# A change to a kernel

A Trainium2 kernel in Tile for eight cores. Each change is traced through the code before it is run; then its result is given, and at the end why.

## The inputs

From the reference program:

~~~python
kernel_name = 'mk_decoder_postln_d1_seqx_r8_7f6edc'
~~~

The reference program's inputs, by name, type and shape, before any split over the cores:

~~~text
x: bfloat16 [8, 256, 128]
ctx_1024: bfloat16 [8, 512, 128]
L0_attn_W_DKV: bfloat16 [128, 32]
L0_attn_W_UK: bfloat16 [32, 128]
L0_attn_W_UV: bfloat16 [32, 128]
L0_attn_W_UQ: bfloat16 [128, 128]
L0_attn_W_O: bfloat16 [128, 128]
L0_xattn_w_q: bfloat16 [128, 128]
L0_xattn_w_k: bfloat16 [128, 128]
L0_xattn_w_v: bfloat16 [128, 128]
L0_xattn_w_o: bfloat16 [128, 128]
L0_ffn_Wg: bfloat16 [128, 8]
L0_ffn_W1: bfloat16 [8, 128, 256]
L0_ffn_W2: bfloat16 [8, 256, 128]
~~~

## The kernel

This version passes the check below.

~~~python
import concourse.bass as bass
import concourse.tile as tile
from concourse import mybir
F32 = mybir.dt.float32
BF = mybir.dt.bfloat16
F16 = mybir.dt.float16
FR = mybir.dt.float32r
ACT = mybir.ActivationFunctionType
OP = mybir.AluOpType
EN = mybir.EngineType
AX = mybir.AxisListType
NH, HD, D, T, TK = 16, 8, 128, 256, 512
NE, HID = 8, 256
SCALE = HD ** -0.5
def input_shard_spec():
    return {
        "x": (("core_a", "core_b", "hbm"), None, None),
        "ctx_1024": (("core_a", "core_b", "hbm"), None, None),
    }
def kernel(tc, ins, outs):
    nc = tc.nc
    x, ctx = ins["x"], ins["ctx_1024"]
    out = outs[0]
    with (
        tc.sbuf_pool(name="const", bufs=1) as cp,
        tc.sbuf_pool(name="work", bufs=2) as wp,
        tc.sbuf_pool(name="pbuf", bufs=4) as pp,
        tc.psum_pool(name="ps_s", bufs=2) as ps_s,
        tc.psum_pool(name="ps_v", bufs=1) as ps_v,
        tc.psum_pool(name="ps_m", bufs=3) as ps_m,
    ):
        def misc(dt=F32):
            return ps_m.tile([128, 512], dt, name="m")
        x3 = cp.tile([128, 2, D], BF, name="x3")
        with tc.manual_schedule(engines={EN.PE, EN.Activation, EN.DVE, EN.Pool}):
            body(tc, nc, ins, x, ctx, x3, cp, wp, pp, ps_s, ps_v, misc)
        every = cp.tile([128, 8, 2, D], BF, name="every")
        with tc.collective(replica_groups=[list(range(8))], shared_outs=[every[:]], sems=1) as cc:
            (recv,) = cc.sems
            n = cc.remote_dma_broadcast_einops(every[:].rearrange("p r t d -> p r (t d)"),
                                               x3[:].rearrange("p t d -> p (t d)"), remote_sem=recv,
                                               repeat="R p f -> S p R f")
            cc.wait_inc(recv, n, acquire=[every[:]])
        nc.sync.dma_start(out=out[:, :, :].rearrange("r (t p) d -> p r t d", p=128), in_=every[:])
def body(tc, nc, ins, x, ctx, x3, cp, wp, pp, ps_s, ps_v, misc):
    def load(q, name, src, shape):
        t = cp.tile(shape, BF, name=name)
        q.dma_start(out=t[:], in_=src)
        return t
    def twice(nm):
        return ins[nm][:, :].unsqueeze(0).broadcast_to([2, 32, 128])
    q_ = nc.sync
    xs = load(q_, "xs", x[0].rearrange("(t p) d -> p t d", p=128), [128, 2, D])
    wdkv = load(q_, "wdkv", ins["L0_attn_W_DKV"][:, :], [128, 32])
    wuq = load(q_, "wuq", ins["L0_attn_W_UQ"][:, :], [128, 128])
    wuk = load(q_, "wuk", twice("L0_attn_W_UK"), [64, 128])
    wuv = load(q_, "wuv", twice("L0_attn_W_UV"), [64, 128])
    cs = load(q_, "cs", ctx[0].rearrange("(t p) d -> p t d", p=128), [128, 4, D])
    raw = {}
    for nm in ("w_k", "w_v", "w_q"):
        raw[nm] = load(q_, "raw_" + nm, ins["L0_xattn_" + nm][:, :], [128, 128])
    wo1 = load(q_, "wo1", ins["L0_attn_W_O"][:, :], [128, 128])
    raw["w_o"] = load(q_, "raw_w_o", ins["L0_xattn_w_o"][:, :], [128, 128])
    wg = load(q_, "wg", ins["L0_ffn_Wg"][:, :], [128, NE])
    w1 = load(q_, "w1", ins["L0_ffn_W1"].rearrange("e d h -> d e h"), [128, NE, HID])
    w2 = load(q_, "w2", ins["L0_ffn_W2"].rearrange("e (c p) d -> p e c d", p=128), [128, NE, 2, D])
    ones = cp.tile([128, 128], BF, name="ones")
    nc.vector.memset(ones[:], 1.0)
    hot = ps_v.tile([128, 512], F32, name="pv")
    def heat(n):
        for _ in range(n):
            nc.tensor.matmul(hot[:, 0:128], lhsT=ones[:], rhs=ones[:], start=True, stop=True)
    heat(18)
    dummy = cp.tile([128, 1], F32, name="dummy")
    nc.scalar.activation(dummy[:], ones[:, 0:1], ACT.Exp)
    ident = cp.tile([128, 128], BF, name="ident")
    nc.gpsimd.affine_select(out=ident[:], in_=ones[:, 0:128], pattern=[[-1, 128]], base=0,
                            channel_multiplier=1, compare_op=OP.is_equal, fill=0.0)
    maskn = cp.tile([128, 4, 128], BF, name="maskn")
    nc.vector.memset(maskn[:], 0.0)
    nc.gpsimd.affine_select(out=maskn[:], in_=maskn[:], pattern=[[0, 4], [1, 128]], base=0,
                            channel_multiplier=-1, compare_op=OP.is_ge, fill=-1e30)
    nhalf = cp.tile([128, 1], F32, name="nhalf")
    nc.vector.memset(nhalf[:], -0.5)
    mc = cp.tile([64, 1], F32, name="mc")
    nc.vector.memset(mc[0:32], 0.0)
    nc.vector.memset(mc[32:64], -1.0)
    va1 = cp.tile([128, 2, NH, 32], FR, name="va1")
    onef = cp.tile([128, 1], F32, name="onef")
    nc.vector.memset(onef[:], 1.0)
    zeros = cp.tile([128, 1], BF, name="zeros")
    nc.vector.memset(zeros[:], 0.0)
    mq = cp.tile([128, 1], F32, name="mq")
    mk = cp.tile([128, 1], F32, name="mk")
    idv = ident[:].rearrange("p (g a b d) -> p g a b d", g=4, a=2, b=2)
    nc.vector.tensor_reduce(mq[:], idv[:, :, :, 1], axis=AX.XYZ, op=OP.add, negate=True)
    nc.vector.tensor_reduce(mk[:], idv[:, :, 1].rearrange("p g b d -> p g (b d)"), axis=AX.XY, op=OP.add, negate=True)
    k2 = cp.tile([128, TK], F16, name="k2")
    va2 = cp.tile([128, 4, NH, 9], F16, name="va2")
    q2 = [cp.tile([128, 4, 512], F16, name=f"q2_{t}") for t in range(2)]
    qs = [cp.tile([128, 512], F16, name=f"qs_{t}") for t in range(2)]
    wq4 = cp.tile([128, 4, 128], F16, name="wq4")
    wd2 = cp.tile([128, 2, 32], BF, name="wd2")
    nc.vector.tensor_copy(wd2[:], wdkv[:].unsqueeze(1).broadcast_to([128, 2, 32]))
    xT = cp.tile([128, T], BF, name="xT")
    pt = misc(BF)
    for t in range(2):
        nc.tensor.transpose(pt[:, t * 128:(t + 1) * 128], xs[:, t, :], ident[:])
    nc.vector.tensor_copy(xT[:], pt[:, 0:T])
    def quad(eng, w, name):
        n = w.shape[0]
        wx = cp.tile([n, 512], BF, name=name)
        eng.tensor_copy(wx[:].rearrange("p (h r d) -> p h r d", h=16, r=4),
                        w[:].rearrange("p (h d) -> p h d", d=8).unsqueeze(2).broadcast_to([n, 16, 4, 8]))
        return wx
    wuqx = quad(nc.vector, wuq, "wuqx")
    wukx = quad(nc.gpsimd, wuk, "wukx")
    def split(ps, dst, m, name):
        hi = wp.tile(list(ps.shape), F16, name="hi" + name)
        nc.scalar.copy(hi[:], ps)
        nc.vector.scalar_tensor_tensor(dst, hi[:], m, ps, op0=OP.mult, op1=OP.add)
    ch = cp.tile([64, T], F16, name="ch")
    q1 = cp.tile([128, 2, 512], F16, name="q1")
    k1 = cp.tile([128, 2, 512], F16, name="k1")
    def proj(dst, w, src):
        for s in range(4):
            nc.tensor.matmul(dst[:, s * 128:(s + 1) * 128], lhsT=w[:, s * 128:(s + 1) * 128], rhs=src, start=True, stop=True)
    def s_tile():
        return ps_s.tile([128, 2, 512], F32, name="s")
    def mask_mm(ps):
        for b in range(2):
            nc.tensor.matmul(ps[:, b], lhsT=ident[:], rhs=maskn[:].rearrange("p s q -> p (s q)"),
                             start=True, stop=False, skip_group_check=True)
    v, p = nc.vector, nc.gpsimd
    tok = [slice(0, 128), slice(128, 256)]
    def hi(ps, name):
        t = wp.tile(list(ps.shape), F16, name="hi" + name)
        nc.scalar.copy(t[:], ps)
        return t
    def lo(dst, t, m, ps):
        nc.vector.scalar_tensor_tensor(dst, t[:], m, ps, op0=OP.mult, op1=OP.add)
    pc = misc()
    wd2f = wd2[:].rearrange("p r c -> p (r c)")
    for t in tok:
        nc.tensor.matmul(pc[0:64, t], lhsT=wd2f, rhs=xT[:, t], start=True, stop=True)
    hc = hi(pc[0:64, tok[0]], "c")
    lo(ch[:, tok[0]], hc, mc[:], pc[0:64, tok[0]])
    pq0 = misc()
    proj(pq0, wuqx, xT[:, tok[0]])
    hq = hi(pq0[:], "q")
    lo(q1[:, 0], hq, mq[:], pq0[:])
    hc = hi(pc[0:64, tok[1]], "c")
    lo(ch[:, tok[1]], hc, mc[:], pc[0:64, tok[1]])
    heat(3)
    pk0 = misc()
    proj(pk0, wukx, ch[:, tok[0]])
    hk = hi(pk0[:], "k")
    lo(k1[:, 0], hk, mk[:], pk0[:])
    sm = [s_tile(), s_tile()]
    mask_mm(sm[0])
    pq1 = misc()
    proj(pq1, wuqx, xT[:, tok[1]])
    hq = hi(pq1[:], "q")
    def setup_rest():
        mask_mm(sm[1])
        lo(q1[:, 1], hq, mq[:], pq1[:])
        yield
        pk1 = misc()
        proj(pk1, wukx, ch[:, tok[1]])
        hk = hi(pk1[:], "k")
        pv_ = misc()
        for t in range(2):
            nc.tensor.matmul(pv_[:, t * 128:(t + 1) * 128], lhsT=ch[:, t * 128:(t + 1) * 128], rhs=wuv[:],
                             start=True, stop=True)
        nc.vector.tensor_copy(va1[:, :, :, 0:8], pv_[:, 0:256].rearrange("p (t h d) -> p t h d", t=2, h=NH))
        lo(k1[:, 1], hk, mk[:], pk1[:])
        yield
    p.tensor_copy(va1[:].rearrange("p t h d -> p (t h d)"), zeros[:].broadcast_to([128, 1024]))
    p.tensor_copy(va1[:, :, :, 8], ones[:, 0:32].rearrange("p (t h) -> p t h", t=2))
    identr = cp.tile([128, 128], FR, name="identr")
    identf = cp.tile([128, 128], F32, name="identf")
    p.tensor_copy(identf[:], ident[:])
    p.tensor_copy(identr[:], ident[:])
    p.memset(wq4[:], 0.0)
    p.memset(va2[:], 1.0)
    for t in range(2):
        p.memset(q2[t][:], 0.0)
    def self_unit(t, kt, half):
        def S():
            ps = sm[half] if t == 0 else s_tile()
            for sl in range(4):
                for b in range(2):
                    g = 2 * half + b
                    nc.tensor.matmul(ps[:, b, sl * 128:(sl + 1) * 128],
                                     lhsT=k1[32 * g:32 * g + 32, kt, sl * 128:(sl + 1) * 128],
                                     rhs=q1[32 * g:32 * g + 32, t, sl * 128:(sl + 1) * 128],
                                     start=t == 1, stop=True, skip_group_check=True)
            return ps
        return dict(S=S, dt=FR, kt=kt, half=half, mask=(t == kt and t == 1), cross=False, flat=t == 0)
    def cross_unit(t, kt, half, rows=False):
        def S():
            ps = s_tile()
            for b in range(2):
                j = 2 * half + b
                if rows:
                    nc.tensor.matmul(ps[:, b], lhsT=k2[32 * j:32 * j + 32, kt * 128:(kt + 1) * 128],
                                     rhs=qs[t][32 * j:32 * j + 32, :], start=True, stop=True)
                else:
                    nc.tensor.matmul(ps[:, b], lhsT=k2[:, kt * 128:(kt + 1) * 128], rhs=q2[t][:, j],
                                     start=True, stop=True)
            return ps
        return dict(S=S, dt=BF, kt=kt, half=half, mask=False, cross=True)
    class Attn:
        def __init__(self, units):
            self.units, self.pv, self.ns, self.np, self.ne = units, None, 0, 0, 0
            self.ps, self.pt = {}, {}
        def S(self):
            self.ps[self.ns] = self.units[self.ns]["S"]()
            self.ns += 1
        def E(self):
            i = self.ne
            self.ne += 1
            u = self.units[i]
            pt = pp.tile([128, 8, 128], u["dt"], name="pt")
            nc.scalar.activation(pt[:].rearrange("p h q -> p (h q)"), self.ps.pop(i)[:].rearrange("p b f -> p (b f)"),
                                 ACT.Exp, scale=SCALE)
            self.pt[i] = pt
        def M(self):
            for i, pt in self.pt.items():
                if self.units[i]["mask"]:
                    self.units[i]["mask"] = False
                    nc.gpsimd.affine_select(out=pt[:], in_=pt[:], pattern=[[0, 8], [1, 128]], base=0,
                                            channel_multiplier=-1, compare_op=OP.is_ge, fill=0.0)
        def PV(self):
            i = self.np
            self.np += 1
            u = self.units[i]
            pt = self.pt.pop(i)
            first, last = i == 0, i == len(self.units) - 1
            if u["cross"]:
                if first:
                    self.pv = ps_v.tile([128, NH, 9], F32, name="pv")
                for j in range(8):
                    h = 8 * u["half"] + j
                    nc.tensor.matmul(self.pv[:, h], lhsT=pt[:, j], rhs=va2[:, u["kt"], h],
                                     start=first and j == 0, stop=last, skip_group_check=True)
                return
            if u["flat"]:
                if first:
                    self.pv = ps_v.tile([128, NH, 10], F32, name="pv")
                for b in range(2):
                    for sl in range(4):
                        h = 4 * sl + u["half"] * 2 + b
                        nc.tensor.matmul(self.pv[:, h], lhsT=pt[:, 4 * b + sl], rhs=va1[:, u["kt"], h, 0:10],
                                         start=first and b == 0 and sl == 0, stop=last, skip_group_check=True)
                return
            if first:
                self.pv = ps_v.tile([128, 512], F32, name="pv")
            for b in range(2):
                g = u["half"] * 2 + b
                for sl in range(4):
                    nc.tensor.matmul(self.pv[32 * sl:32 * sl + 32, g * 128:(g + 1) * 128],
                                     lhsT=va1[:, u["kt"], 4 * sl + g], rhs=pt[:, 4 * b + sl],
                                     start=first and b == 0, stop=last, skip_group_check=True)
    def layer_norm(y, dst):
        st = wp.tile([128, 6], F32, name="st")
        nc.vector.bn_stats(st[:], y)
        mv = wp.tile([128, 2], F32, name="mv")
        nc.vector.bn_aggr(mv[:], st[:])
        ve = wp.tile([128, 1], F32, name="ve")
        nc.vector.tensor_scalar(ve[:], mv[:, 1:2], 1e-5, None, op0=OP.add)
        rs = wp.tile([128, 1], F32, name="rs")
        nc.gpsimd.tensor_tensor(rs[:], ve[:], nhalf[:], op=OP.pow)
        nc.vector.tensor_scalar(dst, y, mv[:, 0:1], rs[:], op0=OP.subtract, op1=OP.mult)
    woT = cp.tile([128, 128], FR, name="woT")
    wgf = cp.tile([128, NE], F32, name="wgf")
    x1f = cp.tile([128, 2, D], F32, name="x1f")
    x2f = cp.tile([128, 2, D], F32, name="x2f")
    wo1r = cp.tile([128, 128], FR, name="wo1r")
    rcs = cp.tile([128, 4, 4, 4], F32, name="rcs")
    def norm_out(num, den, wo, py, dst, gi):
        rc = rcs[:, gi]
        nc.vector.reciprocal(rc, den)
        ct = wp.tile([128, 4, 4, 8], FR, name="ct")
        nc.vector.tensor_tensor(ct[:], num, rc.unsqueeze(3).broadcast_to([128, 4, 4, 8]), op=OP.mult)
        yield
        pt = misc(FR)
        nc.tensor.transpose(pt[:, 0:128], ct[:].rearrange("p s g d -> p (s g d)"), identr[:])
        ctT = wp.tile([128, 128], FR, name="ctT")
        nc.vector.tensor_copy(ctT[:], pt[:, 0:128])
        yield
        nc.tensor.matmul(py[:, 0:128], lhsT=ctT[:], rhs=wo, start=False, stop=True)
        layer_norm(py[:, 0:128], dst)
        yield
        yield
    def flat_out(at, t, dst):
        py = misc()
        nc.tensor.matmul(py[:, 0:128], lhsT=ident[:], rhs=xs[:, t], start=True, stop=False)
        pv = at.pv[:].rearrange("p (s g) d -> p s g d", g=4)
        yield from norm_out(pv[:, :, :, 0:8], pv[:, :, :, 8], wo1r[:], py, dst, t)
    def self_out(at, t, dst):
        un = wp.tile([128, 512], FR, name="un")
        nc.vector.tensor_copy(un[:], at.pv[:])
        yield
        py = misc()
        nc.tensor.matmul(py[:, 0:128], lhsT=ident[:], rhs=xs[:, t], start=True, stop=False)
        pu = misc(FR)
        for i in range(4):
            nc.tensor.transpose(pu[:, i * 128:(i + 1) * 128], un[:, i * 128:(i + 1) * 128], identr[:])
        puv = pu[:].rearrange("p (g s r) -> p s g r", g=4, s=4)
        yield from norm_out(puv[:, :, :, 0:8], puv[:, :, :, 8], wo1r[:], py, dst, t)
    def attn_out(at, t, wo, res, idn, dst):
        py = misc()
        nc.tensor.matmul(py[:, 0:128], lhsT=idn, rhs=res, start=True, stop=False)
        pv = at.pv[:].rearrange("p (s g) d -> p s g d", g=4)
        yield from norm_out(pv[:, :, :, 0:8], pv[:, :, :, 8], wo, py, dst, 2 + t)
    def cross_q(t):
        pt = misc()
        nc.tensor.transpose(pt[:, 0:128], x1f[:, t], identf[:])
        x1T = wp.tile([128, 128], F16, name="x1T")
        nc.vector.tensor_copy(x1T[:], pt[:, 0:128])
        yield
        pq = misc()
        for s in range(4):
            nc.tensor.matmul(pq[:, s * 128:(s + 1) * 128], lhsT=wq4[:, s], rhs=x1T[:], start=True, stop=True)
        (nc.scalar.copy if t == 0 else nc.vector.tensor_copy)(qs[t][:], pq[:])
        yield
        for j in range(4):
            nc.vector.tensor_copy(q2[t][32 * j:32 * j + 32, j, :], qs[t][32 * j:32 * j + 32, :])
        yield
    cxT = cp.tile([128, TK], BF, name="cxT")
    wkv = cp.tile([128, 2, 128], BF, name="wkv")
    def cross_setup():
        nc.gpsimd.tensor_copy(wo1r[:], wo1[:])
        pt = misc(BF)
        for t in range(4):
            nc.tensor.transpose(pt[:, t * 128:(t + 1) * 128], cs[:, t, :], ident[:])
        nc.vector.tensor_copy(cxT[:], pt[:])
        yield
        pw = misc(BF)
        for i, nm in enumerate(("w_k", "w_v", "w_q", "w_o")):
            nc.tensor.transpose(pw[:, i * 128:(i + 1) * 128], raw[nm][:], ident[:])
        nc.vector.tensor_copy(wkv[:].rearrange("p a b -> p (a b)"), pw[:, 0:256])
        nc.vector.tensor_copy(woT[:], pw[:, 384:512])
        for i in range(4):
            nc.vector.tensor_copy(wq4[:, i].rearrange("p (j i d) -> p j i d", j=4, i=4)[:, :, i],
                                  pw[:, 256:384].rearrange("p (j i d) -> p j i d", j=4, i=4)[:, :, i])
        yield
        pk = misc()
        nc.tensor.matmul(pk[:], lhsT=wkv[:, 0], rhs=cxT[:], start=True, stop=True)
        nc.vector.tensor_copy(k2[:], pk[:])
        yield
        pv = misc()
        for t in range(4):
            nc.tensor.matmul(pv[:, t * 128:(t + 1) * 128], lhsT=cxT[:, t * 128:(t + 1) * 128], rhs=wkv[:, 1],
                             start=True, stop=True)
        nc.vector.tensor_copy(va2[:, :, :, 0:8], pv[:].rearrange("p (t h d) -> p t h d", t=4, h=NH))
        yield
    top2 = cp.tile([128, 8], F32, name="top2")
    class Moe:
        def __init__(self, t):
            self.t = t
            self.x2T = wp.tile([128, 128], F16, name="x2T")
            self.x2Tf = wp.tile([128, 128], F32, name="x2Tf")
            self.h2 = wp.tile([128, NE, 2, 128], BF, name="h2")
            self.u = wp.tile([128, NE, 2, 128], BF, name="u")
            self.ys = wp.tile([128, NE, 128], BF, name="ys")
            self.ce = wp.tile([128, NE], F32, name="ce")
        def xT(self, pts):
            for pt in pts:
                nc.tensor.transpose(pt[:, 0:128], x2f[:, self.t], identf[:])
            if len(pts) == 2:
                nc.scalar.copy(self.x2T[:], pts[0][:, 0:128])
            else:
                nc.vector.tensor_copy(self.x2T[:], pts[0][:, 0:128])
            nc.vector.tensor_copy(self.x2Tf[:], pts[-1][:, 0:128])
        def gate1(self):
            pl = misc()
            nc.tensor.matmul(pl[:, 0:NE], lhsT=self.x2Tf[:], rhs=wgf[:], start=True, stop=True)
            self.lg = wp.tile([128, NE], F32, name="lg")
            nc.vector.tensor_copy(self.lg[:], pl[:, 0:NE])
            top = wp.tile([128, 8], F32, name="top")
            nc.vector.max(top[:], self.lg[:])
            self.nm = wp.tile([128, 1], F32, name="nm")
            nc.vector.tensor_scalar(self.nm[:], top[:, 0:1], -1.0, None, op0=OP.mult)
            nc.vector.tensor_copy(top2[:, 0:2], top[:, 0:2])
            self.rep = wp.tile([128, 8], F32, name="rep")
            nc.vector.match_replace(self.rep[:], top2[:], self.lg[:], 1e30)
        def gate2(self):
            self.ex = wp.tile([128, NE], F32, name="ex")
            self.z = wp.tile([128, 1], F32, name="z")
            nc.scalar.activation(self.ex[:], self.lg[:], ACT.Exp, bias=self.nm[:], accum_out=self.z[:])
        def gate3(self):
            em = wp.tile([128, NE], F32, name="em")
            s12 = wp.tile([128, 1], F32, name="s12")
            nc.vector.scalar_tensor_tensor(em[:], self.rep[:], 1e29, self.ex[:], op0=OP.is_gt, op1=OP.mult,
                                           accum_out=s12[:])
            den = wp.tile([128, 1], F32, name="den")
            nc.vector.scalar_tensor_tensor(den[:], self.z[:], 1e-8, s12[:], op0=OP.mult, op1=OP.add)
            rd = wp.tile([128, 1], F32, name="rd")
            nc.vector.reciprocal(rd[:], den[:])
            nc.vector.tensor_scalar(self.ce[:], em[:], rd[:], None, op0=OP.mult)
        def hid(self, j, ph):
            for e in range(2):
                for c in range(2):
                    nc.tensor.matmul(ph[:, (e * 2 + c) * 128:(e * 2 + c + 1) * 128],
                                     lhsT=w1[:, 2 * j + e, c * 128:(c + 1) * 128], rhs=self.x2T[:],
                                     start=True, stop=True)
        def view(self, x, j):
            return x[:, 2 * j:2 * j + 2].rearrange("p e c t -> p (e c t)")
        def relu(self, j, ph, act):
            if act:
                nc.scalar.activation(self.view(self.u, j), ph, ACT.Relu)
            else:
                nc.vector.tensor_scalar(self.view(self.u, j), ph, 0.0, None, op0=OP.max)
        def sq(self, j, eng):
            uv, hv = self.view(self.u, j), self.view(self.h2, j)
            if eng is nc.scalar:
                nc.scalar.activation(hv, uv, ACT.Square)
            else:
                eng.tensor_tensor(hv, uv, uv, op=OP.mult)
        def res(self):
            self.py = misc()
            nc.tensor.matmul(self.py[:, 0:128], lhsT=identf[:], rhs=x2f[:, self.t], start=True, stop=False,
                             skip_group_check=True)
        def w2(self, b, pe_):
            for e in range(4):
                for c in range(2):
                    nc.tensor.matmul(pe_[:, e * 128:(e + 1) * 128], lhsT=self.h2[:, 4 * b + e, c],
                                     rhs=w2[:, 4 * b + e, c], start=e == 0 and c == 0, stop=c == 1,
                                     skip_group_check=True)
        def scale(self, b, pe_, n):
            o = 4 * b
            if n:
                nc.vector.tensor_tensor(self.ys[:, o:o + n], pe_[:, 0:n * 128].rearrange("p (e d) -> p e d", e=n),
                                        self.ce[:, o:o + n].unsqueeze(2).broadcast_to([128, n, 128]), op=OP.mult)
            for e in range(n, 4):
                nc.scalar.activation(self.ys[:, o + e], pe_[:, e * 128:(e + 1) * 128], ACT.Copy,
                                     scale=self.ce[:, o + e:o + e + 1])
        def comb(self, b):
            for e in range(4):
                nc.tensor.matmul(self.py[:, 0:128], lhsT=ident[:], rhs=self.ys[:, 4 * b + e], start=False,
                                 stop=b == 1 and e == 3, skip_group_check=True)
        def again(self):
            self.xT([misc()])
            self.gate1()
            self.gate2()
            self.gate3()
            for j in range(4):
                ph = misc()
                self.hid(j, ph)
                self.relu(j, ph[:], False)
                self.sq(j, nc.vector)
        def fin(self):
            layer_norm(self.py[:, 0:128], x3[:, self.t])
    flag = cp.tile([1, 1], mybir.dt.int32, name="flag")
    def guard():
        r = rcs[:].rearrange("p a b c -> p (a b c)")
        cl = wp.tile([128, 64], F32, name="cl")
        nc.vector.tensor_scalar(cl[:], r, 1e-30, 1e25, op0=OP.max, op1=OP.min)
        cnt = wp.tile([128, 1], F32, name="cnt")
        nc.vector.scalar_tensor_tensor(cl[:], cl[:], 1.0, r, op0=OP.mult, op1=OP.is_equal, accum_out=cnt[:])
        yield
        pf = misc()
        nc.tensor.matmul(pf[0:1, 0:1], lhsT=cnt[:], rhs=onef[:], start=True, stop=True)
        nc.vector.tensor_scalar(flag[:], pf[0:1, 0:1], 1e9, None, op0=OP.is_lt)
        yield
    def exact():
        def sb(shape, name, dt=F32):
            return wp.tile(shape, dt, name="f_" + name)
        def attention(t, nk, qw, qsrc, kw, ksrc, vals, wo, idn, res, dst, causal):
            ctx_ = sb([128, 128], "ctx")
            with tc.For_i(0, 128, 8) as h:
                hs = bass.ds(h, 8)
                qwh = sb([qw.shape[0], 8], "qwh", qsrc.dtype)
                nc.vector.tensor_copy(qwh[:], qw[:, hs])
                kwh = sb([kw.shape[0], 8], "kwh", ksrc.dtype)
                nc.vector.tensor_copy(kwh[:], kw[:, hs])
                pp_ = misc()
                nc.tensor.matmul(pp_[0:8, 0:128], lhsT=qwh[:], rhs=qsrc, start=True, stop=True)
                qh = sb([8, 128], "qh")
                nc.vector.tensor_copy(qh[:], pp_[0:8, 0:128])
                pp_ = misc()
                nc.tensor.matmul(pp_[0:8, 0:nk], lhsT=kwh[:], rhs=ksrc, start=True, stop=True)
                kh = sb([8, 512], "kh")
                nc.vector.tensor_copy(kh[:, 0:nk], pp_[0:8, 0:nk])
                pp_ = misc()
                nc.tensor.matmul(pp_[:, 0:nk], lhsT=qh[:], rhs=kh[:, 0:nk], start=True, stop=True)
                sc = sb([128, 512], "sc")
                nc.vector.tensor_copy(sc[:, 0:nk], pp_[:, 0:nk])
                if causal:
                    nc.gpsimd.affine_select(out=sc[:, 0:nk], in_=sc[:, 0:nk], pattern=[[-1, nk]], base=128 * t,
                                            channel_multiplier=1, compare_op=OP.is_ge, fill=-3e38)
                mx = sb([128, 1], "mx")
                nc.vector.tensor_reduce(mx[:], sc[:, 0:nk], axis=AX.X, op=OP.max)
                nc.vector.tensor_scalar(sc[:, 0:nk], sc[:, 0:nk], mx[:], None, op0=OP.subtract)
                ex = sb([128, 512], "ex")
                ls = sb([128, 1], "ls")
                nc.scalar.activation(ex[:, 0:nk], sc[:, 0:nk], ACT.Exp, scale=SCALE, accum_out=ls[:])
                pp_ = misc()
                for c in range(nk // 128):
                    nc.tensor.transpose(pp_[:, c * 128:(c + 1) * 128], ex[:, c * 128:(c + 1) * 128], identf[:])
                et = sb([128, 512], "et")
                nc.vector.tensor_copy(et[:, 0:nk], pp_[:, 0:nk])
                pp_ = misc()
                for c in range(nk // 128):
                    nc.tensor.matmul(pp_[:, 0:8], lhsT=et[:, c * 128:(c + 1) * 128], rhs=vals[:, c, hs],
                                     start=c == 0, stop=c == nk // 128 - 1)
                nc.vector.reciprocal(ls[:], ls[:])
                nc.vector.tensor_scalar(ctx_[:, hs], pp_[:, 0:8], ls[:], None, op0=OP.mult)
            pp_ = misc()
            nc.tensor.transpose(pp_[:, 0:128], ctx_[:], identf[:])
            ctT = sb([128, 128], "ctT", FR)
            nc.vector.tensor_copy(ctT[:], pp_[:, 0:128])
            py = misc()
            nc.tensor.matmul(py[:, 0:128], lhsT=idn, rhs=res, start=True, stop=False)
            nc.tensor.matmul(py[:, 0:128], lhsT=ctT[:], rhs=wo, start=False, stop=True)
            layer_norm(py[:, 0:128], dst)
        pp_ = misc()
        nc.tensor.matmul(pp_[0:32, 0:T], lhsT=wdkv[:], rhs=xT[:], start=True, stop=True)
        cf = sb([32, T], "cf")
        nc.vector.tensor_copy(cf[:], pp_[0:32, 0:T])
        ukf = sb([32, 128], "ukf")
        nc.vector.tensor_copy(ukf[:], wuk[0:32])
        uvf = sb([32, 128], "uvf")
        nc.vector.tensor_copy(uvf[:], wuv[0:32])
        vals = sb([128, 4, 128], "vals")
        pp_ = misc()
        for c in range(2):
            nc.tensor.matmul(pp_[:, c * 128:(c + 1) * 128], lhsT=cf[:, c * 128:(c + 1) * 128], rhs=uvf[:],
                             start=True, stop=True)
        nc.vector.tensor_copy(vals[:, 0:2].rearrange("p c d -> p (c d)"), pp_[:, 0:T])
        for t in range(2):
            attention(t, T, wuq, xT[:, tok[t]], ukf, cf[:], vals, wo1r[:], ident[:], xs[:, t], x1f[:, t], True)
        wqf = sb([128, 128], "wqf")
        for i in range(4):
            nc.vector.tensor_copy(wqf[:].rearrange("p (j i d) -> p j i d", j=4, i=4)[:, :, i],
                                  wq4[:, i].rearrange("p (j i d) -> p j i d", j=4, i=4)[:, :, i])
        pp_ = misc()
        for c in range(4):
            nc.tensor.matmul(pp_[:, c * 128:(c + 1) * 128], lhsT=cxT[:, c * 128:(c + 1) * 128], rhs=wkv[:, 1],
                             start=True, stop=True)
        nc.vector.tensor_copy(vals[:].rearrange("p c d -> p (c d)"), pp_[:])
        for t in range(2):
            pp_ = misc()
            nc.tensor.transpose(pp_[:, 0:128], x1f[:, t], identf[:])
            xq = sb([128, 128], "xq")
            nc.vector.tensor_copy(xq[:], pp_[:, 0:128])
            attention(t, TK, wqf, xq[:], wkv[:, 0], cxT[:], vals, woT[:], identf[:], x1f[:, t], x2f[:, t], False)
    a0 = Attn([self_unit(0, 0, h) for h in range(2)])
    a1 = Attn([self_unit(1, kt, h) for kt in range(2) for h in range(2)])
    c0 = Attn([cross_unit(0, kt, h, kt == 0) for kt in range(4) for h in range(2)])
    c1 = Attn([cross_unit(1, kt, h) for kt in range(4) for h in range(2)])
    def chain(*gens):
        for g in gens:
            yield from g
    def step(g, n=1):
        for _ in range(n):
            next(g, None)
    setup = cross_setup()
    rest = setup_rest()
    nc.vector.memset(top2[:], 3e38)
    a0.S()
    a0.E()
    step(rest)
    a0.S()
    step(rest)
    a1.S()
    a0.PV()
    a0.E()
    step(setup)
    a1.E()
    a0.PV()
    out0 = chain(flat_out(a0, 0, x1f[:, 0]), cross_q(0))
    a1.S()
    step(out0)
    a1.E()
    step(setup)
    a1.PV()
    step(out0)
    a1.S()
    a1.E()
    a1.M()
    step(out0)
    a1.PV()
    a1.S()
    a1.E()
    step(setup)
    a1.PV()
    a1.M()
    step(setup)
    step(out0, 2)
    a1.PV()
    nc.vector.tensor_copy(wgf[:], wg[:])
    step(out0)
    c0.S()
    c0.E()
    step(out0)
    out1 = chain(self_out(a1, 1, x1f[:, 1]), cross_q(1))
    step(out1)
    for i in range(8):
        if i:
            c0.E()
        (c0 if i < 7 else c1).S()
        if i:
            c0.PV()
        step(out1)
    out2 = attn_out(c0, 0, woT[:], x1f[:, 0], identf[:], x2f[:, 0])
    m0, m1 = Moe(0), Moe(1)
    for i in range(8):
        c1.E()
        if i == 6:
            m0.gate2()
        if i == 0:
            c0.PV()
        if i < 7:
            c1.S()
        if i:
            c1.PV()
        if i < 4:
            step(out2)
        elif i == 4:
            m0.xT([misc()])
        elif i == 5:
            m0.gate1()
            ph = misc()
            m0.hid(0, ph)
            m0.relu(0, ph[:], False)
            m0.sq(0, nc.vector)
        elif i == 6:
            ph = misc()
            m0.hid(1, ph)
            m0.gate3()
            m0.relu(1, ph[:], False)
            m0.sq(1, nc.gpsimd)
    c1.PV()
    out3 = attn_out(c1, 1, woT[:], x1f[:, 1], identf[:], x2f[:, 1])
    step(out3)
    gd = guard()
    ph = s_tile()
    for j in (2, 3):
        m0.hid(j, ph[:, j - 2])
        m0.relu(j, ph[:, j - 2], True)
        m0.sq(j, nc.scalar)
        step(out3)
        step(gd)
    with tc.If(tc.nc.values_load(flag[:], min_val=0, max_val=1)):
        exact()
        m0.again()
    m0.res()
    pw = s_tile()
    m0.w2(0, pw[:, 0])
    m0.scale(0, pw[:, 0], 4)
    m0.w2(1, pw[:, 1])
    ph = s_tile()
    m1.xT([ph[:, 0], ph[:, 1]])
    m0.scale(1, pw[:, 1], 0)
    ph = [s_tile(), s_tile()]
    m1.hid(0, ph[0][:, 0])
    m1.relu(0, ph[0][:, 0], True)
    m1.gate1()
    m1.gate2()
    m1.hid(1, ph[0][:, 1])
    m1.relu(1, ph[0][:, 1], True)
    m1.hid(2, ph[1][:, 0])
    m1.relu(2, ph[1][:, 0], True)
    m1.hid(3, ph[1][:, 1])
    m1.relu(3, ph[1][:, 1], True)
    m0.comb(0)
    m0.comb(1)
    m1.sq(0, nc.vector)
    m1.gate3()
    m1.sq(1, nc.vector)
    m1.sq(2, nc.vector)
    m1.res()
    pw = s_tile()
    m1.w2(0, pw[:, 0])
    m1.sq(3, nc.vector)
    m0.fin()
    m1.scale(0, pw[:, 0], 4)
    m1.w2(1, pw[:, 1])
    m1.scale(1, pw[:, 1], 2)
    m1.comb(0)
    m1.comb(1)
    m1.fin()
~~~

## The check

Each version is built for the chip and then run in the instruction-level simulator with its race detector on. The run must end, and the outputs must be finite and agree with the reference within bounds. A version can fail by a data race, a semaphore race, a deadlock, NaN or inf, wrong values, a read of memory that it has not written, or a refusal by the build. The simulator fills memory that was never written with NaN and refuses most reads of bytes that still belong to an earlier tile. Tile gives a tile its slot at its first write; tiles of one tag take their slots in the order in which the code first writes them, while other ready work may be reordered; a deadlock over slots is found when the kernel is built. The race detector takes semaphore waits and drains, with what follows from them, as order. Queue order serves between TensorE's matmuls and transposes, except in the row-tile case below; on another engine it does not order a compute instruction's write after an earlier compute instruction's read, whatever the distance. It also counts as data races, when nothing orders them, two engines on one PSUM bank and 32-partition quadrant, reads included; two matmuls from different row tiles of one tiling mode into one bank and quadrant; and two Pool instructions in which different Q7 cores both read or both write the same 16 partitions, the cores being counted from each operand's start partition. A wait on an engine's compute instruction covers its earlier compute instructions. Most reads of SBUF or PSUM bytes last written under another tensor's name are refused, padding included.

## Change 1, to the kernel above

~~~diff
--- before.py
+++ after.py
@@ -25,7 +25,7 @@
         tc.sbuf_pool(name="const", bufs=1) as cp,
         tc.sbuf_pool(name="work", bufs=2) as wp,
         tc.sbuf_pool(name="pbuf", bufs=4) as pp,
-        tc.psum_pool(name="ps_s", bufs=2) as ps_s,
+        tc.psum_pool(name="ps_s", bufs=1) as ps_s,
         tc.psum_pool(name="ps_v", bufs=1) as ps_v,
         tc.psum_pool(name="ps_m", bufs=3) as ps_m,
     ):
@@ -125,8 +125,12 @@
     def proj(dst, w, src):
         for s in range(4):
             nc.tensor.matmul(dst[:, s * 128:(s + 1) * 128], lhsT=w[:, s * 128:(s + 1) * 128], rhs=src, start=True, stop=True)
+    turn = [0]
     def s_tile():
-        return ps_s.tile([128, 2, 512], F32, name="s")
+        turn[0] ^= 1
+        return ps_s.tile([128, 2, 512], F32, name="s", offset=4096 * (turn[0] ^ 1))
+    def bank(i, dt=F32):
+        return ps_s.tile([128, 512], dt, name=f"bank{i}", offset=2048 * i)
     def mask_mm(ps):
         for b in range(2):
             nc.tensor.matmul(ps[:, b], lhsT=ident[:], rhs=maskn[:].rearrange("p s q -> p (s q)"),
@@ -408,17 +412,21 @@
                                      start=True, stop=True)
         def view(self, x, j):
             return x[:, 2 * j:2 * j + 2].rearrange("p e c t -> p (e c t)")
-        def relu(self, j, ph, act):
-            if act:
-                nc.scalar.activation(self.view(self.u, j), ph, ACT.Relu)
+        def relu(self, j, ph, eng):
+            uv = self.view(self.u, j)
+            if eng is nc.scalar:
+                nc.scalar.activation(uv, ph, ACT.Relu)
             else:
-                nc.vector.tensor_scalar(self.view(self.u, j), ph, 0.0, None, op0=OP.max)
+                nc.vector.tensor_scalar(uv, ph, 0.0, None, op0=OP.max)
         def sq(self, j, eng):
             uv, hv = self.view(self.u, j), self.view(self.h2, j)
             if eng is nc.scalar:
                 nc.scalar.activation(hv, uv, ACT.Square)
             else:
                 eng.tensor_tensor(hv, uv, uv, op=OP.mult)
+        def act2(self, j, ph, r, s):
+            self.relu(j, ph, r)
+            self.sq(j, s)
         def res(self):
             self.py = misc()
             nc.tensor.matmul(self.py[:, 0:128], lhsT=identf[:], rhs=x2f[:, self.t], start=True, stop=False,
@@ -449,8 +457,7 @@
             for j in range(4):
                 ph = misc()
                 self.hid(j, ph)
-                self.relu(j, ph[:], False)
-                self.sq(j, nc.vector)
+                self.act2(j, ph[:], v, v)
         def fin(self):
             layer_norm(self.py[:, 0:128], x3[:, self.t])
     flag = cp.tile([1, 1], mybir.dt.int32, name="flag")
@@ -463,7 +470,7 @@
         yield
         pf = misc()
         nc.tensor.matmul(pf[0:1, 0:1], lhsT=cnt[:], rhs=onef[:], start=True, stop=True)
-        nc.vector.tensor_scalar(flag[:], pf[0:1, 0:1], 1e9, None, op0=OP.is_lt)
+        nc.vector.tensor_scalar(flag[:], pf[0:1, 0:1], 8191.5, None, op0=OP.is_lt)
         yield
     def exact():
         def sb(shape, name, dt=F32):
@@ -609,77 +616,76 @@
     m0, m1 = Moe(0), Moe(1)
     for i in range(8):
         c1.E()
-        if i == 6:
-            m0.gate2()
         if i == 0:
             c0.PV()
+        if i < 3:
+            step(out2)
+        if i == 4:
+            m0.xT([misc()])
+        if i in (5, 6):
+            if i == 5:
+                m0.gate1()
+            for j in range(2 * i - 10, 2 * i - 8):
+                ph = misc()
+                m0.hid(j, ph)
+                m0.act2(j, ph[:], v, p if j % 2 == 0 else v)
+            if i == 6:
+                m0.gate2()
+                m0.gate3()
         if i < 7:
             c1.S()
         if i:
             c1.PV()
-        if i < 4:
-            step(out2)
-        elif i == 4:
-            m0.xT([misc()])
-        elif i == 5:
-            m0.gate1()
-            ph = misc()
-            m0.hid(0, ph)
-            m0.relu(0, ph[:], False)
-            m0.sq(0, nc.vector)
-        elif i == 6:
-            ph = misc()
-            m0.hid(1, ph)
-            m0.gate3()
-            m0.relu(1, ph[:], False)
-            m0.sq(1, nc.gpsimd)
+    pw = [bank(0), bank(1)]
+    m0.w2(0, pw[0])
     c1.PV()
     out3 = attn_out(c1, 1, woT[:], x1f[:, 1], identf[:], x2f[:, 1])
+    gd = guard()
+    m0.scale(0, pw[0], 0)
     step(out3)
-    gd = guard()
-    ph = s_tile()
-    for j in (2, 3):
-        m0.hid(j, ph[:, j - 2])
-        m0.relu(j, ph[:, j - 2], True)
-        m0.sq(j, nc.scalar)
-        step(out3)
-        step(gd)
-    with tc.If(tc.nc.values_load(flag[:], min_val=0, max_val=1)):
+    step(gd)
+    m0.w2(1, pw[1])
+    step(out3)
+    step(gd)
+    m0.scale(1, pw[1], 0)
+    step(out3)
+    bad = nc.values_load(flag[:], min_val=0, max_val=1)
+    m0.res()
+    with tc.If(bad):
         exact()
         m0.again()
-    m0.res()
-    pw = s_tile()
-    m0.w2(0, pw[:, 0])
-    m0.scale(0, pw[:, 0], 4)
-    m0.w2(1, pw[:, 1])
-    ph = s_tile()
-    m1.xT([ph[:, 0], ph[:, 1]])
-    m0.scale(1, pw[:, 1], 0)
-    ph = [s_tile(), s_tile()]
-    m1.hid(0, ph[0][:, 0])
-    m1.relu(0, ph[0][:, 0], True)
+        m0.res()
+        m0.w2(0, pw[0])
+        m0.w2(1, pw[1])
+        m0.scale(0, pw[0], 4)
+        m0.scale(1, pw[1], 4)
+    m1.xT([misc(), misc()])
+    ph = [bank(2), bank(3), misc(), misc()]
+    a = nc.scalar
+    m1.hid(0, ph[0])
+    m1.relu(0, ph[0][:], a)
+    m1.hid(1, ph[1])
+    m1.relu(1, ph[1][:], a)
     m1.gate1()
+    m1.sq(0, v)
+    m1.hid(2, ph[2])
+    m1.relu(2, ph[2][:], a)
     m1.gate2()
-    m1.hid(1, ph[0][:, 1])
-    m1.relu(1, ph[0][:, 1], True)
-    m1.hid(2, ph[1][:, 0])
-    m1.relu(2, ph[1][:, 0], True)
-    m1.hid(3, ph[1][:, 1])
-    m1.relu(3, ph[1][:, 1], True)
+    m1.sq(1, v)
+    m1.hid(3, ph[3])
+    m1.relu(3, ph[3][:], v)
+    m1.sq(2, a)
+    m1.sq(3, v)
+    m1.gate3()
     m0.comb(0)
     m0.comb(1)
-    m1.sq(0, nc.vector)
-    m1.gate3()
-    m1.sq(1, nc.vector)
-    m1.sq(2, nc.vector)
     m1.res()
-    pw = s_tile()
-    m1.w2(0, pw[:, 0])
-    m1.sq(3, nc.vector)
+    pw = [bank(0), bank(1)]
+    m1.w2(0, pw[0])
     m0.fin()
-    m1.scale(0, pw[:, 0], 4)
-    m1.w2(1, pw[:, 1])
-    m1.scale(1, pw[:, 1], 2)
+    m1.scale(0, pw[0], 0)
+    m1.w2(1, pw[1])
+    m1.scale(1, pw[1], 4)
     m1.comb(0)
     m1.comb(1)
     m1.fin()
~~~

### Trace

1. The diff, hunk by hunk.
- Pool `ps_s` goes from `bufs=2` to `bufs=1`.
- `s_tile` alternates offsets 0 and 4096. `bank(i)` is a new [128,512] tile at 2048*i under names bank0 to bank3.
- `relu` takes an engine, and `act2` pairs `relu` and `sq`. `again` uses `act2(j, ph[:], v, v)`.
- The guard threshold goes from 1e9 to 8191.5.
- In the c1 loop, `out2` steps, `m0.xT`, gates and `hid` for j 0..3 move ahead of `c1.S`.
- `m0.w2`, `m0.scale` and a first `m0.res()` move before the `If`. The `If` body gains `m0.res()`, two `w2` and two `scale`.
- The m1 tail uses banks 2, 3 and two `misc` tiles, then banks 0 and 1.

2. PSUM space. A tile "s" is 2*512*4 = 4096 bytes, two banks. Offsets 0 and 4096 cover 8192 bytes, four banks. `ps_v` adds one and `ps_m` three, which makes 8, the whole of PSUM. The printed lines do not show how the pool treats `offset=` with one buffer; the names and numbers are consistent with explicit placement.

3. Offset sequence. The first call gives `turn[0]` = 1 and offset 0; the second gives 4096. There are 2 calls for `sm`, 4 for a1, 8 for c0 and 8 for c1, 22 in all. Call 21 (c1 unit 6) lies in banks 0 and 1, and call 22 (unit 7) in banks 2 and 3. Could `bank(0)` hit a live tile? `m0.w2(0, pw[0])` comes after the loop, where `c1.E()` for units 6 and 7 has been issued. Only those reads have to finish, and ACT waits for nothing later on PE, so no cycle forms.

4. Row tiles in `self_unit`. Bank b of a tile takes only g = 2*half+b. a1's units alternate half 0, 1, 0, 1, on offsets 0, 4096, 0, 4096, so each bank sees one g, with an exponential's read between uses. No pair from two row tiles of one tiling mode meets in one bank.

5. The c1 loop. `out2` needs three steps to reach `layer_norm(py[:, 0:128], dst)`; i = 0, 1, 2 supply them. i = 0 runs `c0.PV()` before `step(out2)`, so `c0.pv` is complete when read. `c1.PV` first runs at i = 1, after the reciprocal and product that read the old `pv` were issued. i = 4 transposes x2f. i = 5 runs `gate1` and j = 0, 1; i = 6 runs j = 2, 3, then `gate2` and `gate3`. Thus `h2` for experts 0..7 and `ce` exist before `w2` and `scale`.

6. Engine legality. `p` gets only `sq` for j = 0 and 2, reading `u` and writing `h2`, both SBUF. The Trainium skill's PSUM page bars GpSimd from PSUM, and neither operand is there. `relu` from PSUM runs on ACT or DVE. In `scale` with n = 0, four ACT copies take `ce` as a per-partition scale, a form already used here.

7. `w2` flags. Only e = 0, c = 0 has start; it clears the written bits of the bank, and later columns overwrite and then add. `pw[0]` and `pw[1]` are separate banks. This also holds on a second run inside the `If`.

8. The guard. `rcs` has 4*16 = 64 columns, so all in range gives 64 per partition and 64*128 = 8192. With 1e9 the comparison is always true, so before the change the `If` was always taken. With 8191.5 the flag is 0 whenever every reciprocal lies in [1e-30, 1e25]. `step(out3)` writes the last group (`2 + t` = 3) before `step(gd)` reads it. The flag is now a real branch, and the not-taken route must stand alone.

9. Are the fast values sound on that route? For self attention, `mq` and `mk` give four products of high and residual halves, which sum to full q·k. The t = 0 mask sits in PSUM before the scores; t = 1 masks units 2 and 3 through `M()`. For cross attention, head 4j+s matches `h = 8 * u["half"] + j`. Denominators come from the ones columns. Nothing here goes wrong, though the bounds are not printed.

10. Does `out3` complete? It is stepped three times before the `If`, so x2f[:, 1] is written on both routes. `misc` holds at most py, pt and pf together, three slots.

11. Now `res` on both sides of the branch. Its first line is `self.py = misc()`. The call before the `If` creates one tile, P1, and writes it with `start=True`. The body then traces `m0.res()` again, so `self.py` is rebound to a fresh tile, P2, whose first write is a matmul inside the body. This Python rebinding happens at trace time whatever the flag is at run time.

12. After the `If`, `m0.comb(0)` issues `nc.tensor.matmul(self.py[:, 0:128], ..., start=False, ...)`, and `m0.fin()` reads `self.py`. Both name P2. P1 has no accessor after its residual matmul, so its slot can be released at once.

13. Is P2 perhaps the same slot as P1? After P1 the traced body makes: `exact` start 2; two attentions of 7 each, 14; cross values 1; two of 1+7, 16; `again` 1+1+4 = 6. That is 39, so P2 is the 40th. On a turn of three slots, 40 mod 3 = 1, a different slot. With a free-list choice coincidence is possible but nothing printed asks for it.

14. Not-taken route, flag 0. P2's slot holds what an earlier `misc` tile left, for example out3's `py`, `pt`, or the guard's `pf`. No start has been issued for P2. By the Trainium skill's PSUM page, a matmul without `first_mm` adds where the bit is set and overwrites where it is clear. So `comb` either adds to leftovers or loses the residual x2f. `fin` normalizes that sum into x3[:, 0]. The leftovers are finite, so the first 128 tokens of each core come out finite and wrong.

15. Would the simulator refuse instead? `fin` reads 128 columns on 128 partitions, all written by `comb` under P2's name, so that read closes. The only stale access is the accumulate inside the matmul, which written bits govern. Whether it counts as a read of another tile's bytes is not printed; that leaves a refusal as the second possibility.

16. The other tiles written in the body are `pw`, `h2`, `ys`, `ce`, `x2T` and `u`. Each is created before the branch and not rebound, apart from `lg`, `ex`, `z` and `rep`, which are consumed inside it. Only `py` escapes.

17. The m1 tail. `m1.xT([misc(), misc()])` takes two slots beside P2, three in total. `gate1` and `ph[2]`, `ph[3]` follow as those are read out. Banks 2 and 3 overlay c1 unit 7, already read. `m1.res()` follows `m0.comb`. No fault found.

18. Weighing. Unless the drawn inputs push a denominator out of range, the branch is skipped and m0's expert sum lands on a tile without its residual. The forecast is wrong finite values, with a refused stale access next in likelihood; an input draw that always raises the flag would hide it.

Verdict before the run: it gives wrong values (chance of passing: 17 in 100).

### Result

The version read memory that it had not written, or went out of bounds.

~~~text
concourse.bass_interp.WorkerFailure: Worker process crashed during simulation: 1 (exit code 1), 2 (exit code 1), 3 (exit code 1), 4 (exit code 1), 5 (exit code 1), 6 (exit code 1), 7 (exit code 1), 8 (exit code 1)
Worker 1 raised RuntimeError: Attempt to read data for psum tensor m_1208 (id: 101) accessed memory that's potentially conflicting with
- m_748 (line 33, id: 54)
- m_830 (line 33, id: 60)
~~~

## Trying a fix

Steps 11 to 15 found it. m_1208, id 101, is likely P2; ids 54 and 60 fit `ph` of j = 3 and `pf`, whose leftovers `comb` accumulates onto when the arm is skipped. One `m0.res()` after the join names one tile and reads x2f from either route.

~~~diff
--- before.py
+++ after.py
@@ -651,13 +651,12 @@
     step(out3)
     bad = nc.values_load(flag[:], min_val=0, max_val=1)
-    m0.res()
     with tc.If(bad):
         exact()
         m0.again()
-        m0.res()
         m0.w2(0, pw[0])
         m0.w2(1, pw[1])
         m0.scale(0, pw[0], 4)
         m0.scale(1, pw[1], 4)
+    m0.res()
     m1.xT([misc(), misc()])
     ph = [bank(2), bank(3), misc(), misc()]
~~~

The start matmul of `m0.py` now runs on both routes, before `m0.comb(0)`, under the name that `comb` and `fin` read. The arm keeps all three `misc` slots; after it `py` holds one while two serve `m1.xT`, `pl` and `ph[2]`, `ph[3]`, each freed by its copy or `relu`. The remaining risk is a fault that the crash hid in the m1 tail, or values of the fast route outside the bounds. Neither shows in the code. Chance of passing: 86 in 100.

The patched version was refused by the build.

~~~text
(Matmult: I-367)Source Kernel "test_kernel:timed_kernel"File "kernel.py",line 266 [INTERNAL_ERROR] [NCC_IXCG864] ISA check failed - Please open a support ticket at https:/issues/new. You may also be able to obtain more information using the 'XLA_IR_DEBUG' and 'XLA_HLO_DEBUG' environment variables.
~~~

### A second try, on top of the first

The conflict over m_1208 is no longer reported; now the build names a Matmult, I-367, at line 266. Counting the printed lines, 266 is the last `nc.tensor.matmul` of `PV`, the form a1 uses: `lhsT` is 32 columns of `va1` in float32r, and the output starts at partition 32 * sl. The Trainium skill's PSUM page says that float32r matmuls force col_grp to 0xf, which likely sits badly with a 32-column tile at 32, 64 or 96. Neither the change nor the first patch edits that line, and the kernel before passed with it, so which encoded field trips the check is not printed. A repair has to give a1 matmuls of a form outside that one. The flat form of a0 is there already: a full 128-column `lhsT` and `va1[..., 0:10]` as `rhs`, with `flat_out` reading the result.

~~~diff
--- before.py
+++ after.py
@@ -201,5 +201,5 @@
                                      start=t == 1, stop=True, skip_group_check=True)
             return ps
-        return dict(S=S, dt=FR, kt=kt, half=half, mask=(t == kt and t == 1), cross=False, flat=t == 0)
+        return dict(S=S, dt=FR, kt=kt, half=half, mask=(t == kt and t == 1), cross=False, flat=True)
     def cross_unit(t, kt, half, rows=False):
         def S():
@@ -604,5 +604,5 @@
     c0.E()
     step(out0)
-    out1 = chain(self_out(a1, 1, x1f[:, 1]), cross_q(1))
+    out1 = chain(flat_out(a1, 1, x1f[:, 1]), cross_q(1))
     step(out1)
     for i in range(8):
~~~

Line 266 is traced no more. Both forms share the head map 4 * sl + g, and `M` still masks `pt` first. `flat_out` reads `pv` in its first step, before `c0.PV` claims the slot; its chain needs 7 steps where 9 are given. One start clears the bank, and 16 * 10 columns fit it. The risk is that the refusal has another origin and moves to another matmul, since the old kernel built with this line. Chance of passing: 64 in 100.

The patched version passed the check.

The run confirms that one `m0.res()` after the join cures the stale accumulate, and the last build passed; not run on a chip. It gives up the residual's place before the `If` and replaces the column-tiled PV of a1, leaving `self_out` unused. The first hunk alone was refused by the build, and the second was not tried alone. The col_grp reading stays a guess: the first kernel passed "with this line", so the claim that a repair "has to give a1 matmuls of a form outside that one" is unproven.

## Why change 1 failed

The deciding rule for the first fault is the check's: most reads of SBUF or PSUM bytes last written under another tensor's name are refused. The kernel before was protected by its one `m0.res()` after the `If`, which wrote the tile that `comb` adds to on both routes.

By the Trainium skill's PSUM rule, a chip would add to stale data or overwrite, losing x2f either way (not run).

The second failure is a refusal by the build, with NCC_IXCG864, at the last matmul of `PV`. The same source line passed in the kernel above, so the form alone does not explain it. The PSUM page's remark on a forced col_grp concerns which quadrants' written bits were cleared; it does not establish an illegal instruction. The last run shows only that a version without that matmul builds and gives right values. Which encoded field was refused, and what brought it on, stays open.

The trace in hindsight. Steps 11 to 13 hold and lead to the cause. The last sentence of step 14, that the tokens come out finite and wrong, and step 15 went astray, and step 18 inherited it. Step 15 says of the accumulate: "Whether it counts as a read of another tile's bytes is not printed". Written bits alone were assumed to govern the access.

The check's text prints the rule: "Most reads of SBUF or PSUM bytes last written under another tensor's name are refused, padding included." Step 14 had already said that a matmul without `first_mm` adds where the bit is set, and adding needs the old contents. Joining the two puts the refusal before any output exists, so a read fault should have ranked above wrong values.

Step 14 is also loose where it says `comb` "either adds to leftovers or loses the residual": the residual sits in the first tile and is lost in both cases. Step 16's list is incomplete: the body also writes `x1f`, `x2f`, `x2Tf` and `top2`, and `gate1` rebinds `nm` as well; its conclusion that only `py` escapes still holds.

The build's refusal lies at a line that the change leaves alone, and reading the diff gave no sign of it. The patched version avoids that matmul by giving a1 the flat form that a0 already used; this is a way past the refusal, not an explanation of it.

To carry over. When a call that creates a tile and stores it on an object is repeated inside a runtime branch, check which tile the code after the join uses and whether the untaken route wrote it. Count a `start=False` matmul as a possible read of the old PSUM bytes.
